# A change to a kernel

A Trainium2 kernel in raw Bass. Each change is traced through the code before it is run; then its result is given, and at the end why.

## The inputs

From the reference program:

~~~python
kernel_name = 'mk_gnn_preln_d2_gnn_r32_da72ae'
_drawn_inputs = setup_inputs
def setup_inputs(seed: int=0):
    np.random.seed(seed)
    _w = jnp.asarray
    def _rec_inputs():
        import jax
        import jax.numpy as jnp
        _gk = jax.random.key(seed)
        x = -0.0002928 + 1 * jax.random.normal(jax.random.fold_in(_gk, 1), (256, 512), jnp.float32)
        src = jax.random.randint(jax.random.fold_in(_gk, 2), (8192,), 0, 256, jnp.int32)
        dst = jax.random.randint(jax.random.fold_in(_gk, 3), (8192,), 0, 256, jnp.int32)
        _o = jnp.argsort(dst, stable=True)
        src = src[_o]
        dst = dst[_o]
        return (x, src, dst)
    x, src, dst = _rec_inputs()
    def _L0_gnn_setup():
        import jax, jax.numpy as jnp
        import numpy as np
        N = 256
        D = 512
        E = 8192
        STEPS = 3
        key = jax.random.key(seed)
        k1, k2, k3 = jax.random.split(key, 3)
        x = jax.random.normal(k1, (N, D), dtype=jnp.float32)
        edge_index = jax.random.randint(k2, (2, E), 0, N, dtype=jnp.int32)
        W = jax.random.normal(k3, (D, D), dtype=jnp.float32) / np.sqrt(D)
        b = jnp.zeros((D,), dtype=jnp.float32)
        diffusion_weights = jnp.ones((STEPS + 1,), dtype=jnp.float32) / (STEPS + 1)
        return {'x': x, 'edge_index': edge_index, 'W': W, 'b': b, 'diffusion_weights': diffusion_weights}
    _L0_gnn_all = _L0_gnn_setup()
    _L0_gnn_in = {k: v for k, v in _L0_gnn_all.items() if k in ('W', 'b', 'diffusion_weights')}
    del _L0_gnn_all
    def _L1_gnn_setup():
        import jax, jax.numpy as jnp
        import numpy as np
        NUM_NODES = 256
        NUM_EDGES = 8192
        IN_C = 512
        OUT_C = 512
        key = jax.random.key(seed)
        k1, k2, k3, k4 = jax.random.split(key, 4)
        x = jax.random.normal(k1, (NUM_NODES, IN_C), dtype=jnp.float32)
        edge_index = jax.random.randint(k2, (2, NUM_EDGES), 0, NUM_NODES, dtype=jnp.int64)
        W = jax.random.normal(k3, (OUT_C, IN_C), dtype=jnp.float32) * (1.0 / np.sqrt(IN_C))
        b = jax.random.normal(k4, (OUT_C,), dtype=jnp.float32) * 0.01
        return {'x': x, 'edge_index': edge_index, 'W': W, 'b': b}
    _L1_gnn_all = _L1_gnn_setup()
    _L1_gnn_in = {k: v for k, v in _L1_gnn_all.items() if k in ('W', 'b')}
    del _L1_gnn_all
    return {'x': x, 'src': src, 'dst': dst, 'L0_gnn_W': _L0_gnn_in['W'], 'L0_gnn_b': _L0_gnn_in['b'], 'L0_gnn_diffusion_weights': _L0_gnn_in['diffusion_weights'], 'L1_gnn_W': _L1_gnn_in['W'], 'L1_gnn_b': _L1_gnn_in['b']}
def setup_inputs(seed=0):
    import zlib
    import numpy as np
    out = dict(_drawn_inputs(seed))
    spreads = {'L0_gnn_b': (0.0, 0.1), 'L0_gnn_diffusion_weights': (0.25, 0.6)}
    factors = {'L1_gnn_b': 6.683}
    for name, (base, spread) in spreads.items():
        noise = np.random.default_rng([zlib.crc32(name.encode()), seed]).standard_normal(out[name].shape)
        drawn = base * np.exp(spread * noise) if base else spread * noise
        out[name] = jnp.asarray(drawn.astype(out[name].dtype))
    for name, factor in factors.items():
        out[name] = (out[name] * factor).astype(out[name].dtype)
    return out
~~~

## The kernel

This version passes the check below. Parts that the changes do not touch are left out, as marked.

~~~python
from contextlib import ExitStack
import concourse.bass as bass
from concourse import mybir
F32 = mybir.dt.float32
BF16 = mybir.dt.bfloat16
FP16 = mybir.dt.float16
FP8 = mybir.dt.float8e5
I32 = mybir.dt.int32
U16 = mybir.dt.uint16
ALU = mybir.AluOpType
ACT = mybir.ActivationFunctionType
P = 128
EPS = 1e-5
def gnn_kernel(nc: bass.Bass, x, src, dst, w0, b0, dw, w1, b1, out):
    N, D = x.shape
    E = src.shape[0]
    NB = N // P
    DB = D // P
    CH = E // P
    BATCH = 8
    NBATCH = CH // BATCH
    GROUP_OF = [0, 0, 0, 1, 1, 1, 2, 2]
    NG = GROUP_OF[-1] + 1
    FOLD = 4096.0
    ONE8, FOLD8 = 60.0, 108.0
    ROUND = 1.5 * 2.0 ** 23 * FOLD
# ... lines 27 to 35 stand in the diff
    with ExitStack() as ctx:
        def sb(name, shape, dt):
            return ctx.enter_context(nc.sbuf_tensor(name, shape, dt))
        def sem(name):
            return ctx.enter_context(nc.semaphore(name))
        bank = [ctx.enter_context(nc.psum_tensor(f"bank{i}", [P, 512], F32)) for i in range(8)]
        count_ps = [bank[0], bank[1], bank[0]]
        h0T_ps = [bank[2], bank[3]]
        h_ps = [bank[4], bank[5]]
# ... lines 45 to 47 left out
        small_ps = bank[3]
        z0_ps = bank[2]
        z1_ps = [bank[0], bank[1]]
        w1T_ps = [bank[2], bank[3]]
# ... lines 52 to 54 left out
        x_sb = sb("x_sb", [P, NB, D], F32)
        w0_sb = sb("w0_sb", [P, DB, D], F32)
        w1_sb = sb("w1_sb", [P, DB, D], F32)
        b0_row = sb("b0_row", [P, D], F32)
        b1_row = sb("b1_row", [P, D], F32)
        dw_sb = sb("dw_sb", [P, 4], F32)
        iota_lo = sb("iota_lo", [P, SB], U16)
        iota_hi = sb("iota_hi", [P, SA, 2], U16)
        ident = sb("ident", [P, P], F32)
        ident_bf = sb("ident_bf", [P, P], BF16)
        eye = sb("eye", [P, NB, N], BF16)
        ones = sb("ones", [P, 1], BF16)
        eps = sb("eps", [P, 1], F32)
        field = sb("field", [P, 4, CH, 2], U16)
        parity = sb("parity", [P, 2, CH, 2], U16)
        upper = sb("upper", [P, CH, 2], BF16)
        byte_s = sb("byte_s", [P, CH, 2], BF16)
        shift_d = sb("shift_d", [P, CH, 2], BF16)
        byte_d = sb("byte_d", [P, CH, 2], BF16)
        hi_s = sb("hi_s", [P, CH, SA, 2], BF16)
        lo_s = sb("lo_s", [P, CH, SB], BF16)
        lov_s = sb("lov_s", [P, CH, SB], BF16)
        hi_d = sb("hi_d", [P, CH, TA, 2], BF16)
        lo_d = sb("lo_d", [P, CH, TB], BF16)
        lov_d = sb("lov_d", [P, CH, TB], BF16)
        hot_s = sb("hot_s", [P, CH, N // 2], U16)
        hot_d = sb("hot_d", [P, CH, P // 2], U16)
        rounded = sb("rounded", [P, NG, N], F32)
        low = sb("low", [P, N], BF16)
# ... lines 84 to 100 stand in the diff
        poly = sb("poly", [P, NB, N], F32)
        deg = sb("deg", [P, NB], F32)
        droot = sb("droot", [P, NB], F32)
        dinv = sb("dinv", [P, NB], F32)
        dpart = sb("dpart", [P, 3, NB], BF16)
# ... lines 106 to 130 stand in the diff
        rest = sb("rest", [P, NB, D], F32)
        o_sb = sb("o_sb", [P, NB, D], F32)
        src_in, dst_in, dw_in, b0_in, b1_in = (sem(n) for n in ("src_in", "dst_in", "dw_in", "b0_in", "b1_in"))
        x_in = [sem(f"x_in{m}") for m in range(NB)]
        w0_in = [sem(f"w0_in{k}") for k in range(2)]
        w1_in = sem("w1_in")
        iota_ok, ident_ok, eye_ok, const_ok = (sem(n) for n in ("iota_ok", "ident_ok", "eye_ok", "const_ok"))
        zero_ok, identb_ok = sem("zero_ok"), sem("identb_ok")
        own_low, own_high = sem("own_low"), sem("own_high")
        fields_ok, bytes_ok, halves_ok, lov_ok = (sem(n) for n in ("fields_ok", "bytes_ok", "halves_ok", "lov_ok"))
# ... lines 141 to 159 stand in the diff
        def _(sp):
            sp.dma_start(idx[:, 0, :], src.rearrange("(p c) -> p c", p=P)).then_inc(src_in, 16)
            for m in range(NB):
                sp.dma_start(x_sb[:, m, :], x[m * P:(m + 1) * P, :]).then_inc(x_in[m], 16)
# ... lines 164 to 166 left out
            sp.dma_start(b0_row[:], b0.rearrange("(a d) -> a d", a=1).broadcast_to([P, D])).then_inc(b0_in, 16)
            sp.dma_start(w1_sb[:], w1.rearrange("(k p) n -> p k n", p=P)).then_inc(w1_in, 16)
            sp.dma_start(b1_row[:], b1.rearrange("(a d) -> a d", a=1).broadcast_to([P, D])).then_inc(b1_in, 16)
            for m in range(NB):
                for c in range(2):
                    sp.wait_ge(o_ok, 2 * m + c + 1)
                    sp.dma_start(out[m * P:(m + 1) * P, c * HALF:(c + 1) * HALF],
                                 o_sb[:, m, c * HALF:(c + 1) * HALF]).then_inc(stored, 16)
            sp.wait_ge(stored, 16 * 2 * NB)
        @block.gpsimd
        def _(pool):
# ... lines 178 to 183 left out
            pool.iota(iota_hi[:], [[1, SA], [0, 2]], base=0, channel_multiplier=0,
                      allow_small_or_imprecise_dtypes=True).then_inc(iota_ok, 1)
            pool.memset(ident[:], 0.0).then_inc(zero_ok, 1)
            pool.memset(eye[:], 0.0).then_inc(zero_ok, 1)
            pool.memset(ones[:], 1.0).then_inc(const_ok, 1)
            pool.memset(eps[:], EPS).then_inc(const_ok, 1)
            pool.wait_ge(zero_ok, 3)
            pool.affine_select(ident[:], ident[:], pattern=[[1, P]], compare_op=ALU.not_equal, fill=1.0,
# ... lines 192 to 197 stand in the diff
            act.dma_start(dw_sb[:], dw.rearrange("(a d) -> a d", a=1).broadcast_to([P, 4])).then_inc(dw_in, 16)
            act.preload_act_table(ACT.Sqrt)
# ... lines 200 to 254 stand in the diff
                act.activation(gT[:, c], g_ps[c][:, 0:N], ACT.Copy).then_inc(gT_act, 1)
            take_w1(3)
            for m in range(NB):
                act.activation(x1[:, m], u[:, m], ACT.Copy, scale=einv[:, m:m + 1]).then_inc(x1_ok, 1)
        @block.vector
        def _(dve):
            halves = idx[:].bitcast(U16).rearrange("p s (c t) -> p s c t", t=2)
            def low_half(s):
                return halves[:, s, :, 0:1].broadcast_to([P, CH, 2])
# ... lines 264 to 274 stand in the diff
            dve.tensor_scalar(parity[:, 0], low_half(0), 1, None, ALU.bitwise_and)
            field_of(0, 0, 5, SA - 1)
            field_of(1, 0, 1, SB - 1)
            dve.wait_ge(dst_in, 16)
            dve.tensor_scalar(parity[:, 1], low_half(1), 1, None, ALU.bitwise_and).then_inc(parity_ok, 1)
            field_of(2, 1, 4, TA - 1)
            field_of(3, 1, 1, TB - 1)
            dve.tensor_scalar(upper[:], low_half(1), float(P), FOLD8 - ONE8, ALU.is_ge, ALU.mult).then_inc(fields_ok, 1)
# ... lines 283 to 305 stand in the diff
                i0 = hi[:, c].rearrange("p c a (n t) -> p c a n t", n=1).broadcast_to([P, BATCH, na, nb // 2, 2])
# ... lines 307 to 313 stand in the diff
                dve.wait_ge(rounded_ok, g + 1)
                v = count_ps[g][:, 0:N]
                if g == 0:
                    dve.tensor_scalar(flags[:, g, 1], v, FOLD, None, ALU.is_ge)
                    dve.scalar_tensor_tensor(flags[:, g, 0], rounded[:, g], ROUND, v, ALU.subtract,
                                             ALU.not_equal).then_inc(decoded, 1)
                    return
                dve.wait_ge(decoded, g)
                dve.scalar_tensor_tensor(low[:], rounded[:, g], ROUND, v, ALU.subtract,
                                         ALU.not_equal).then_inc(low_ok, 1)
# ... lines 324 to 371 stand in the diff
                                         accum_out=rowsum[:, m:m + 1]).then_inc(adj_ok, 1)
            dve.wait_ge(adj_ok, NB)
            dve.tensor_scalar(deg256[:], rowsum[:], 1.0, 1.0 / SCALE, ALU.max, ALU.mult).then_inc(deg256_ok, 1)
# ... lines 375 to 395 stand in the diff
                dve.scalar_tensor_tensor(em[:, 1, m], m2_ps[m][:, 0:N], einv[:, m:m + 1], em[:, 0, m], ALU.mult,
                                         ALU.subtract).then_inc(emlo_ok, 1)
            dve.wait_ge(dws_ok, 1)
            for m in range(NB):
# ... lines 400 to 487 stand in the diff
                                         ALU.add).then_inc(rest_ok, 1)
            for m in range(NB):
                dve.wait_ge(rest_ok, m + 1)
                for c in range(2):
                    cols = slice(c * HALF, (c + 1) * HALF)
                    dve.wait_ge(o_done, 2 * m + c + 1)
                    dve.scalar_tensor_tensor(o_sb[:, m, cols], o_ps[m][c][:, 0:HALF], dout[:, m:m + 1], rest[:, m, cols],
                                             ALU.mult, ALU.add).then_inc(o_ok, 1)
        @block.tensor
        def _(pe):
            def cols(m):
                return slice(m * P, (m + 1) * P)
# ... lines 500 to 502 left out
            for _ in range(WARMUP):
                pe.matmul(sym_ps[0][:, 0:P], ident_bf[:], ident_bf[:], start=True, stop=True)
            def turn_h0(m):
                pe.wait_ge(h0_ok, m + 1)
                for k in range(DB):
                    last = pe.transpose(h0T_ps[m][:, cols(k)], h0[:, m, cols(k)], ident[:])
                last.then_inc(h0T_done, 1)
# ... lines 510 to 520 stand in the diff
            def times_w0(m, k):
                if k == 0:
                    pe.wait_ge(h0T_ok, m + 1)
                pe.wait_ge(w0_in[k // 2], 16)
                mm = pe.matmul(h_ps[m][:, :], h0T[:, m, k], w0_sb[:, k], start=(k == 0), stop=(k == DB - 1))
                if k == DB - 1:
                    mm.then_inc(hw_done, 1)
            def count(b):
                g = GROUP_OF[b]
                first, final = b == GROUP_OF.index(g), b == NBATCH - 1 - GROUP_OF[::-1].index(g)
                pe.wait_ge(hot_ok, b + 1)
                if first and g >= 2:
                    pe.wait_ge(decoded, g - 1)
                for c in range(b * BATCH, (b + 1) * BATCH):
                    mm = pe.matmul(count_ps[g][:, 0:N], hot_d8[:, c, :], hot_s8[:, c, :],
# ... lines 536 to 550 stand in the diff
                for k in range(NB):
                    last = pe.matmul(sym_ps[m][:, cols(k)], of[:, k, cols(m)], ident_bf[:],
                                     start=False, stop=(final and k == NB - 1))
                return last
            pe.wait_ge(decoded, NG - 1)
            for m in range(NB):
                add_both(m, prior, True, False)
            times_w0(1, 0)
            pe.wait_ge(own_low, 1)
            pe.wait_ge(own_high, 1)
            for m in range(NB):
                add_both(m, own[:], False, True).then_inc(sym_done, 1)
            times_w0(1, 1)
            pe.wait_ge(adj_ok, NB)
# ... lines 565 to 571 stand in the diff
            times_w0(1, 2)
            for m in range(NB):
                for k in range(NB):
                    pe.wait_ge(emhi_ok, k + 1)
                    pe.matmul(m3_ps[m][:, 0:N], adj[:, k, cols(m)], em[:, 0, k], start=(k == 0), stop=False)
                    pe.wait_ge(emlo_ok, k + 1)
                    mm = pe.matmul(m3_ps[m][:, 0:N], adj[:, k, cols(m)], em[:, 1, k], start=False, stop=(k == NB - 1))
                mm.then_inc(m3_done, 1)
# ... lines 580 to 585 stand in the diff
            mm.then_inc(deg_done, 1)
            for k in range(NB):
                pe.wait_ge(poly_ok, k + 1)
                pe.wait_ge(hw_ok, k + 1)
                mm = pe.matmul(z0_ps[:, :], poly[:, k, cols(0)], hw[:, k], start=(k == 0), stop=(k == NB - 1))
            mm.then_inc(z_done, 1)
            for c in range(2):
                for k in range(NB):
                    mm = pe.matmul(z1_ps[c][:, 0:HALF], poly[:, k, cols(1)], hw[:, k, c * HALF:(c + 1) * HALF],
                                   start=(k == 0), stop=(k == NB - 1))
                mm.then_inc(z_done, 1)
# ... lines 597 to 605 stand in the diff
                    for part, ready in ((0, h1hi_ok), (1, h1lo_ok)):
                        if c % 2 == 0:
                            pe.wait_ge(ready, 2 * k + c // 2 + 1)
                        mm = pe.matmul(g_ps[c][:, 0:N], h1[:, part, k, cols(c)], loop[:, k],
# ... lines 610 to 619 stand in the diff
                mm = pe.matmul(o_ps[m][c][:, 0:HALF], gT[:, k, cols(m)], w1T[:, k, c * HALF:(c + 1) * HALF],
                               start=(k == 0), stop=(k == DB - 1))
                if k == DB - 1:
                    mm.then_inc(o_done, 1)
            for k in range(DB):
                pe.wait_ge((gT_act, gT_dve)[k % 2], k // 2 + 1)
                pe.wait_ge(w1T_ok, k + 1)
# ... lines 627 to 647 left out
~~~

## The check

Each version is built for the chip and then run in the instruction-level simulator with its race detector on. The run must end, and the outputs must be finite and agree with the reference within bounds. A version can fail by a data race, a semaphore race, a deadlock, NaN or inf, wrong values, a read of memory that it has not written, or a refusal by the build. The simulator fills memory that was never written with NaN and refuses most reads of bytes that still belong to an earlier tile.

## Change 1, to the kernel above

~~~diff
--- before.py
+++ after.py
@@ -27,9 +27,8 @@
     assert NB == 2 and len(GROUP_OF) == NBATCH
     assert max(GROUP_OF.count(g) for g in range(NG)) * BATCH * P < FOLD
     assert GROUP_OF.count(NG - 1) * BATCH * P <= FOLD / 2
-    PARTS = 2
     HALF = D // 2
-    WARMUP = 60
+    WARMUP = 50
     SCALE = 256.0
     SA, SB = 8, 16
     TA, TB = 8, 8
@@ -84,17 +83,22 @@
         flags = sb("flags", [P, NG - 1, NB, N], BF16)
         prior = flags[:, NG - 2]
         own = sb("own", [P, NB, N], BF16)
-        prior_loop = sb("prior_loop", [P, NB, N], BF16)
+        prior_eye = sb("prior_eye", [P, NB, N], BF16)
+        total = sb("total", [P, NB, N], BF16)
+        absent = sb("absent", [P, NB, N], BF16)
         loop = sb("loop", [P, NB, N], BF16)
         adj = sb("adj", [P, NB, N], BF16)
         rowsum = sb("rowsum", [P, NB], F32)
         deg256 = sb("deg256", [P, NB], F32)
         e256 = sb("e256", [P, NB], F32)
+        e_hi = sb("e_hi", [P, NB], FP16)
+        e_lo = sb("e_lo", [P, NB], F32)
         einv = sb("einv", [P, NB], F32)
         ea = sb("ea", [P, 2, NB, N], FP16)
         em = sb("em", [P, 2, NB, N], FP16)
         w0deg = sb("w0deg", [P, NB], F32)
         dws = sb("dws", [P, 2], F32)
+        eye_w0 = sb("eye_w0", [P, NB, N], F32)
         adj_w1 = sb("adj_w1", [P, NB, N], F32)
         poly_a = sb("poly_a", [P, NB, N], F32)
         poly_b = sb("poly_b", [P, NB, N], F32)
@@ -106,25 +110,27 @@
         drest = sb("drest", [P, 2, NB], F32)
         rowsq = sb("rowsq", [P, NB], F32)
         dscale = sb("dscale", [P, NB], F32)
+        dscaled = sb("dscaled", [P, NB], F32)
         dbias = sb("dbias", [P, NB], F32)
         igain = sb("igain", [P, NB], F32)
         dout = sb("dout", [P, NB], F32)
-        bsum = sb("bsum", [P, NB], F32)
         beta = sb("beta", [P, NB], F32)
-        stat0_sb = sb("stat0_sb", [P, NB, 6], F32)
-        stat1_sb = sb("stat1_sb", [P, NB, 2, 6], F32)
-        mv = sb("mv", [P, 2, NB, 2], F32)
+        scratch = sb("scratch", [P, 5, D], F32)
+        negmean = sb("negmean", [P, 2, NB], F32)
+        sumsq = sb("sumsq", [P, 2, NB], F32)
         std = sb("std", [P, NB], F32)
         rstd = sb("rstd", [P, NB], F32)
+        usum = sb("usum", [P, 1], F32)
+        stat1_sb = sb("stat1_sb", [P, 2, 6], F32)
+        mv = sb("mv", [P, 2], F32)
         gain = sb("gain", [P, NB], F32)
-        shift = sb("shift", [P, 2, NB], F32)
         h0 = sb("h0", [P, NB, D], F32)
         h0T = sb("h0T", [P, NB, DB, P], F32)
         w1T = sb("w1T", [P, DB, D], F32)
         hw = sb("hw", [P, NB, D], F32)
         xd = sb("xd", [P, NB, D], F32)
         u = sb("u", [P, NB, D], F32)
-        y = sb("y", [P, NB, D], F32)
+        centred = sb("centred", [P, NB, D], F32)
         h1 = sb("h1", [P, 2, NB, D], FP16)
         gT = sb("gT", [P, DB, N], F32)
         x1 = sb("x1", [P, NB, D], F32)
@@ -141,19 +147,24 @@
         parity_ok, act_bytes = sem("parity_ok"), sem("act_bytes")
         hot_ok = sem("hot_ok")
         counted, rounded_ok, decoded, low_ok = (sem(n) for n in ("counted", "rounded_ok", "decoded", "low_ok"))
-        stat0, mv0, std0, rstd0, shift0, h0_ok = (sem(n) for n in ("stat0", "mv0", "std0", "rstd0", "shift0", "h0_ok"))
+        negmean0, sumsq0, std0, rstd0, h0_ok = (sem(n) for n in ("negmean0", "sumsq0", "std0", "rstd0", "h0_ok"))
         h0T_done, h0T_ok, w1T_done, w1T_ok = (sem(n) for n in ("h0T_done", "h0T_ok", "w1T_done", "w1T_ok"))
         hw_done, hw_ok = sem("hw_done"), sem("hw_ok")
-        sym_done, adj_ok, loop_ok, deg256_ok, e256_ok = (sem(n) for n in ("sym_done", "adj_ok", "loop_ok", "deg256_ok", "e256_ok"))
+        sym_done, adj_ok, deg256_ok, e256_ok, ehi_ok, elo_ok = (
+            sem(n) for n in ("sym_done", "adj_ok", "deg256_ok", "e256_ok", "ehi_ok", "elo_ok"))
+        eahi_act = sem("eahi_act")
+        prior_eye_ok, total_ok, absent_ok, loop_ok = (
+            sem(n) for n in ("prior_eye_ok", "total_ok", "absent_ok", "loop_ok"))
         eahi_ok, ealo_ok, einv_ok, m2_done, emhi_ok, emlo_ok, m3_done = (
             sem(n) for n in ("eahi_ok", "ealo_ok", "einv_ok", "m2_done", "emhi_ok", "emlo_ok", "m3_done"))
-        adjw_ok, polya_ok, polyb_ok, poly_ok, w0deg_ok, dws_ok, xd_ok = (
-            sem(n) for n in ("adjw_ok", "polya_ok", "polyb_ok", "poly_ok", "w0deg_ok", "dws_ok", "xd_ok"))
-        deg_done, deg_ok, droot_ok, dinv_ok, dpart_ok, beta_done, beta_ok, dscale_ok, rowsq_ok = (
-            sem(n) for n in ("deg_done", "deg_ok", "droot_ok", "dinv_ok", "dpart_ok", "beta_done", "beta_ok", "dscale_ok", "rowsq_ok"))
-        z_done, u_ok, stat1, mv1, igain_ok, gain_ok, shift1 = (
-            sem(n) for n in ("z_done", "u_ok", "stat1", "mv1", "igain_ok", "gain_ok", "shift1"))
-        y_ok, h1hi_ok, h1lo_ok, g_done, gT_act, gT_dve = (sem(n) for n in ("y_ok", "h1hi_ok", "h1lo_ok", "g_done", "gT_act", "gT_dve"))
+        eyew_ok, adjw_ok, polya_ok, polyb_ok, poly_ok, w0deg_ok, dws_ok, xd_ok = (
+            sem(n) for n in ("eyew_ok", "adjw_ok", "polya_ok", "polyb_ok", "poly_ok", "w0deg_ok", "dws_ok", "xd_ok"))
+        deg_done, deg_ok, droot_ok, dinv_ok, dpart_ok, beta_done, beta_ok, dscale_ok, rowsq_ok, dbias_ok, dout_ok = (
+            sem(n) for n in ("deg_done", "deg_ok", "droot_ok", "dinv_ok", "dpart_ok", "beta_done", "beta_ok",
+                             "dscale_ok", "rowsq_ok", "dbias_ok", "dout_ok"))
+        z_done, u_ok, negmean1, sumsq1, stat1, mv1, igain_ok, gain_ok = (
+            sem(n) for n in ("z_done", "u_ok", "negmean1", "sumsq1", "stat1", "mv1", "igain_ok", "gain_ok"))
+        centred_ok, h1hi_ok, h1lo_ok, g_done, gT_act, gT_dve = (sem(n) for n in ("centred_ok", "h1hi_ok", "h1lo_ok", "g_done", "gT_act", "gT_dve"))
         x1_ok, rest_ok, o_done, o_ok, stored = (sem(n) for n in ("x1_ok", "rest_ok", "o_done", "o_ok", "stored"))
         block = ctx.enter_context(nc.Block())
         @block.sync
@@ -192,6 +203,35 @@
                                base=0, channel_multiplier=-1).then_inc(ident_ok, 1)
             pool.affine_select(eye[:], eye[:], pattern=[[-P, NB], [1, N]], compare_op=ALU.not_equal, fill=1.0,
                                base=0, channel_multiplier=-1).then_inc(eye_ok, 1)
+            pool.wait_ge(eye_ok, 1)
+            pool.wait_ge(decoded, NG - 1)
+            pool.tensor_tensor(prior_eye[:], prior, eye[:], ALU.add).then_inc(prior_eye_ok, 1)
+            pool.wait_ge(prior_eye_ok, 1)
+            pool.wait_ge(own_low, 1)
+            pool.wait_ge(own_high, 1)
+            pool.tensor_tensor(total[:], own[:], prior_eye[:], ALU.add).then_inc(total_ok, 1)
+            for m in range(NB):
+                pool.wait_ge(eyew_ok, m + 1)
+                pool.wait_ge(adjw_ok, m + 1)
+                pool.tensor_tensor(poly_a[:, m], eye_w0[:, m], adj_w1[:, m], ALU.add).then_inc(polya_ok, 1)
+            pool.tensor_tensor(rowsq[:], rowsum[:], rowsum[:], ALU.mult).then_inc(rowsq_ok, 1)
+            pool.wait_ge(deg_ok, 1)
+            pool.tensor_scalar(dscale[:], deg[:], SCALE ** -2, None, ALU.mult).then_inc(dscale_ok, 1)
+            pool.wait_ge(rowsq_ok, 1)
+            pool.wait_ge(dscale_ok, 1)
+            pool.tensor_scalar(dscaled[:], dscale[:], 1.0 / D, None, ALU.mult)
+            pool.tensor_tensor(dbias[:], rowsq[:], dscale[:], ALU.mult).then_inc(dbias_ok, 1)
+            pool.wait_ge(dbias_ok, 1)
+            pool.tensor_scalar(dbias[:], dbias[:], EPS, None, ALU.mult).then_inc(dbias_ok, 1)
+            pool.wait_ge(dinv_ok, 1)
+            pool.tensor_copy(dpart[:, 0], dinv[:]).then_inc(dpart_ok, 1)
+            pool.tensor_scalar(dout[:], dinv[:], 1.0 / SCALE, None, ALU.mult).then_inc(dout_ok, 1)
+            pool.wait_ge(dpart_ok, 1)
+            pool.tensor_tensor(drest[:, 0], dinv[:], dpart[:, 0], ALU.subtract).then_inc(dpart_ok, 1)
+            pool.wait_ge(dpart_ok, 2)
+            pool.tensor_copy(dpart[:, 1], drest[:, 0]).then_inc(dpart_ok, 1)
+            pool.wait_ge(dpart_ok, 3)
+            pool.tensor_tensor(dpart[:, 2], drest[:, 0], dpart[:, 1], ALU.subtract).then_inc(dpart_ok, 1)
         @block.scalar
         def _(act):
             act.dma_start(idx[:, 1, :], dst.rearrange("(p c) -> p c", p=P)).then_inc(dst_in, 16)
@@ -200,55 +240,83 @@
             act.wait_ge(parity_ok, 1)
             act.activation(shift_d[:], parity[:, 1], ACT.Copy, scale=255.0, bias=1.0).then_inc(act_bytes, 1)
             act.activation(byte_s[:], parity[:, 0], ACT.Copy, scale=255.0 * ONE8, bias=ONE8).then_inc(act_bytes, 1)
-            act.wait_ge(const_ok, 2)
-            for m in range(NB):
-                act.wait_ge(mv0, m + 1)
-                act.activation(std[:, m:m + 1], mv[:, 0, m, 1:2], ACT.Sqrt, bias=eps[:, 0:1]).then_inc(std0, 1)
-            for m in range(NB):
-                act.wait_ge(shift0, m + 1)
-                act.activation(h0[:, m], x_sb[:, m], ACT.Relu, scale=rstd[:, m:m + 1],
-                               bias=shift[:, 0, m:m + 1]).then_inc(h0_ok, 1)
-            for m in range(NB):
+            def centre0(m):
+                act.wait_ge(x_in[m], 16)
+                act.activation(scratch[:, m], x_sb[:, m], ACT.Copy, scale=-1.0 / D,
+                               accum_out=negmean[:, 0, m:m + 1]).then_inc(negmean0, 1)
+                act.wait_ge(negmean0, m + 1)
+                act.activation(h0[:, m], x_sb[:, m], ACT.Relu, bias=negmean[:, 0, m:m + 1]).then_inc(h0_ok, 1)
+            def deviation0(m):
+                act.activation(scratch[:, NB + m], x_sb[:, m], ACT.Square, bias=negmean[:, 0, m:m + 1],
+                               accum_out=sumsq[:, 0, m:m + 1]).then_inc(sumsq0, 1)
+            def take_h0(m):
                 act.wait_ge(h0T_done, m + 1)
                 act.activation(h0T[:, m].rearrange("p k n -> p (k n)"), h0T_ps[m][:, :], ACT.Copy).then_inc(h0T_ok, 1)
+            centre0(0)
+            take_h0(0)
+            centre0(1)
+            take_h0(1)
+            for m in range(NB):
+                deviation0(m)
+            act.wait_ge(sumsq0, NB)
+            act.wait_ge(const_ok, 2)
+            act.activation(std[:], sumsq[:, 0], ACT.Sqrt, scale=1.0 / D, bias=eps[:, 0:1]).then_inc(std0, 1)
+            def take_w1(k):
+                act.wait_ge(w1T_done, k + 1)
+                act.activation(w1T[:, k], w1T_ps[k % 2][:, :], ACT.Copy).then_inc(w1T_ok, 1)
             for g in range(NG - 1):
                 act.wait_ge(counted, g + 1)
                 act.activation(rounded[:, g], count_ps[g][:, 0:N], ACT.Copy, bias=ROUND).then_inc(rounded_ok, 1)
+            take_w1(0)
+            take_w1(1)
             act.wait_ge(rounded_ok, NG)
             act.activation(own[:, 1], rounded[:, NG - 1], ACT.Copy, bias=-ROUND).then_inc(own_high, 1)
             act.wait_ge(dw_in, 16)
-            for m in range(NB):
-                act.wait_ge(adj_ok, m + 1)
-                act.activation(adj_w1[:, m], adj[:, m], ACT.Copy, scale=dw_sb[:, 1:2]).then_inc(adjw_ok, 1)
+            act.wait_ge(adj_ok, 1)
+            act.activation(adj_w1[:, 0], adj[:, 0], ACT.Copy, scale=dw_sb[:, 1:2]).then_inc(adjw_ok, 1)
+            act.wait_ge(adj_ok, NB)
+            act.activation(w0deg[:], rowsum[:], ACT.Copy, scale=dw_sb[:, 0:1]).then_inc(w0deg_ok, 1)
+            act.wait_ge(e256_ok, 1)
+            act.activation(ea[:, 0, 1], adj[:, 1], ACT.Copy, scale=e256[:, 1:2]).then_inc(eahi_act, 1)
+            act.wait_ge(eye_ok, 1)
+            act.wait_ge(w0deg_ok, 1)
+            act.activation(eye_w0[:, 0], eye[:, 0], ACT.Copy, scale=w0deg[:, 0:1]).then_inc(eyew_ok, 1)
+            act.activation(adj_w1[:, 1], adj[:, 1], ACT.Copy, scale=dw_sb[:, 1:2]).then_inc(adjw_ok, 1)
+            act.activation(eye_w0[:, 1], eye[:, 1], ACT.Copy, scale=w0deg[:, 1:2]).then_inc(eyew_ok, 1)
             for m in range(NB):
                 act.wait_ge(m2_done, m + 1)
                 act.wait_ge(einv_ok, 1)
                 act.activation(em[:, 0, m], m2_ps[m][:, 0:N], ACT.Copy, scale=einv[:, m:m + 1]).then_inc(emhi_ok, 1)
-            for m in range(NB):
-                act.activation(xd[:, m], x_sb[:, m], ACT.Copy, scale=rowsum[:, m:m + 1]).then_inc(xd_ok, 1)
+            act.wait_ge(total_ok, 1)
+            act.activation(absent[:], total[:], ACT.Relu, scale=-1.0, bias=1.0).then_inc(absent_ok, 1)
+            act.wait_ge(absent_ok, 1)
+            act.activation(loop[:], absent[:], ACT.Copy, scale=-1.0, bias=1.0).then_inc(loop_ok, 1)
             act.wait_ge(deg_ok, 1)
             act.activation(droot[:], deg[:], ACT.Sqrt).then_inc(droot_ok, 1)
-            def root(m):
-                act.wait_ge(mv1, m + 1)
-                act.wait_ge(dscale_ok, 2)
-                act.activation(igain[:, m:m + 1], mv[:, 1, m, 1:2], ACT.Sqrt, scale=dscale[:, m:m + 1],
-                               bias=dbias[:, m:m + 1]).then_inc(igain_ok, 1)
+            for m in range(NB):
+                act.activation(xd[:, m], x_sb[:, m], ACT.Copy, scale=rowsum[:, m:m + 1]).then_inc(xd_ok, 1)
             def value(m, c):
                 half = slice(c * HALF, (c + 1) * HALF)
-                act.wait_ge(shift1, m + 1)
-                act.activation(h1[:, 0, m, half], u[:, m, half], ACT.Relu, scale=gain[:, m:m + 1],
-                               bias=shift[:, 1, m:m + 1]).then_inc(h1hi_ok, 1)
-            def take_w1(k):
-                act.wait_ge(w1T_done, k + 1)
-                act.activation(w1T[:, k], w1T_ps[k % 2][:, :], ACT.Copy).then_inc(w1T_ok, 1)
-            root(0)
+                act.wait_ge(gain_ok, m + 1)
+                act.wait_ge(centred_ok, 2 * m + c + 1)
+                act.activation(h1[:, 0, m, half], centred[:, m, half], ACT.Copy,
+                               scale=gain[:, m:m + 1]).then_inc(h1hi_ok, 1)
+            act.wait_ge(u_ok, 1)
+            act.activation(negmean[:, 1, 0:1], usum[:], ACT.Copy, scale=-1.0 / D).then_inc(negmean1, 1)
+            act.wait_ge(negmean1, 1)
+            act.activation(scratch[:, 2 * NB], u[:, 0], ACT.Square, bias=negmean[:, 1, 0:1],
+                           accum_out=sumsq[:, 1, 0:1]).then_inc(sumsq1, 1)
+            act.wait_ge(dbias_ok, 2)
+            act.wait_ge(sumsq1, 1)
+            act.activation(igain[:, 0:1], sumsq[:, 1, 0:1], ACT.Sqrt, scale=dscaled[:, 0:1],
+                           bias=dbias[:, 0:1]).then_inc(igain_ok, 1)
             value(0, 0)
             value(0, 1)
-            take_w1(0)
-            root(1)
+            act.wait_ge(mv1, 1)
+            act.activation(igain[:, 1:2], mv[:, 1:2], ACT.Sqrt, scale=dscale[:, 1:2],
+                           bias=dbias[:, 1:2]).then_inc(igain_ok, 1)
             value(1, 0)
             value(1, 1)
-            take_w1(1)
             take_w1(2)
             for c in (0, 2):
                 act.wait_ge(g_done, c + 1)
@@ -264,11 +332,10 @@
             def field_of(f, s, shift_by, mask):
                 return dve.tensor_scalar(field[:, f], low_half(s), shift_by, mask,
                                          ALU.logical_shift_right, ALU.bitwise_and)
-            CP = CH // PARTS
             def paired(ap, n):
-                return ap.rearrange("p c (a t) -> p c a t", a=1).broadcast_to([P, CP, n, 2])
+                return ap.rearrange("p c (a t) -> p c a t", a=1).broadcast_to([P, CH, n, 2])
             def shared(ap, n):
-                return ap.rearrange("p (c n) t -> p c n t", c=1).broadcast_to([P, CP, n, 2])
+                return ap.rearrange("p (c n) t -> p c n t", c=1).broadcast_to([P, CH, n, 2])
             def in_pairs(ap):
                 return ap.rearrange("p c (n t) -> p c n t", t=2)
             dve.wait_ge(src_in, 16)
@@ -283,23 +350,20 @@
             dve.wait_ge(fields_ok, 1)
             dve.wait_ge(iota_ok, 2)
             lo_table = iota_lo[:].rearrange("p (n t) -> p n t", t=2)
-            def prepare(part):
-                c = slice(part * CP, (part + 1) * CP)
-                dve.tensor_tensor(in_pairs(lo_d[:, c]), shared(lo_table[:, 0:TB // 2], TB // 2),
-                                  paired(field[:, 3, c], TB // 2), ALU.is_equal)
-                dve.tensor_tensor(in_pairs(lo_s[:, c]), shared(lo_table, SB // 2),
-                                  paired(field[:, 1, c], SB // 2), ALU.is_equal).then_inc(halves_ok, 1)
-                if part == 0:
-                    dve.wait_ge(act_bytes, 1)
-                    dve.scalar_tensor_tensor(byte_d[:], upper[:], ONE8, shift_d[:], ALU.add, ALU.mult).then_inc(bytes_ok, 1)
-                dve.tensor_tensor(hi_d[:, c], shared(iota_hi[:], TA), paired(field[:, 2, c], TA), ALU.is_equal)
-                dve.tensor_tensor(hi_s[:, c], shared(iota_hi[:], SA), paired(field[:, 0, c], SA), ALU.is_equal)
-                dve.wait_ge(halves_ok, part + 1)
-                dve.wait_ge(bytes_ok, 1)
-                dve.tensor_tensor(in_pairs(lov_d[:, c]), in_pairs(lo_d[:, c]), paired(byte_d[:, c], TB // 2), ALU.mult)
-                dve.wait_ge(act_bytes, 2)
-                dve.tensor_tensor(in_pairs(lov_s[:, c]), in_pairs(lo_s[:, c]), paired(byte_s[:, c], SB // 2),
-                                  ALU.mult).then_inc(lov_ok, 1)
+            dve.tensor_tensor(in_pairs(lo_d[:]), shared(lo_table[:, 0:TB // 2], TB // 2),
+                              paired(field[:, 3], TB // 2), ALU.is_equal)
+            dve.tensor_tensor(in_pairs(lo_s[:]), shared(lo_table, SB // 2),
+                              paired(field[:, 1], SB // 2), ALU.is_equal).then_inc(halves_ok, 1)
+            dve.wait_ge(act_bytes, 1)
+            dve.scalar_tensor_tensor(byte_d[:], upper[:], ONE8, shift_d[:], ALU.add, ALU.mult).then_inc(bytes_ok, 1)
+            dve.tensor_tensor(hi_d[:], shared(iota_hi[:], TA), paired(field[:, 2], TA), ALU.is_equal)
+            dve.tensor_tensor(hi_s[:], shared(iota_hi[:], SA), paired(field[:, 0], SA), ALU.is_equal)
+            dve.wait_ge(halves_ok, 1)
+            dve.wait_ge(bytes_ok, 1)
+            dve.tensor_tensor(in_pairs(lov_d[:]), in_pairs(lo_d[:]), paired(byte_d[:], TB // 2), ALU.mult)
+            dve.wait_ge(act_bytes, 2)
+            dve.tensor_tensor(in_pairs(lov_s[:]), in_pairs(lo_s[:]), paired(byte_s[:], SB // 2),
+                              ALU.mult).then_inc(lov_ok, 1)
             def expand(hot, hi, lov, na, nb, b):
                 c = slice(b * BATCH, (b + 1) * BATCH)
                 o = hot[:, c].rearrange("p c (a n t) -> p c a n t", a=na, t=2)
@@ -307,7 +371,6 @@
                 i1 = lov[:, c].rearrange("p c (a n t) -> p c a n t", a=1, t=2).broadcast_to([P, BATCH, na, nb // 2, 2])
                 return dve.tensor_tensor(o, i0, i1, ALU.mult)
             def batch(b):
-                dve.wait_ge(lov_ok, b * BATCH // CP + 1)
                 expand(hot_d, hi_d, lov_d, TA, TB, b)
                 expand(hot_s, hi_s, lov_s, SA, SB, b).then_inc(hot_ok, 1)
             def decode(g):
@@ -324,48 +387,28 @@
                 dve.scalar_tensor_tensor(flags[:, g, 1], v, FOLD, flags[:, g - 1, 1], ALU.is_ge, ALU.max)
                 dve.wait_ge(low_ok, g)
                 dve.tensor_tensor(flags[:, g, 0], low[:], flags[:, g - 1, 0], ALU.max).then_inc(decoded, 1)
-            def norm_stats0(m):
-                dve.wait_ge(x_in[m], 16)
-                dve.bn_stats(stat0_sb[:, m], x_sb[:, m]).then_inc(stat0, 1)
-            def norm_mean0(m):
-                dve.wait_ge(stat0, m + 1)
-                dve.bn_aggr(mv[:, 0, m], stat0_sb[:, m]).then_inc(mv0, 1)
-            prepare(0)
-            batch(0)
-            norm_stats0(0)
-            norm_stats0(1)
-            norm_mean0(0)
-            norm_mean0(1)
-            batch(1)
-            dve.wait_ge(std0, NB)
-            dve.reciprocal(rstd[:], std[:]).then_inc(rstd0, 1)
-            dve.wait_ge(rstd0, 1)
-            for m in range(NB):
-                dve.scalar_tensor_tensor(shift[:, 0, m:m + 1], mv[:, 0, m, 0:1], -1.0, rstd[:, m:m + 1],
-                                         ALU.mult, ALU.mult).then_inc(shift0, 1)
-            batch(2)
-            batch(3)
-            prepare(1)
             def take_hw(m):
-                if m == 0:
-                    dve.wait_ge(b0_in, 16)
+                dve.wait_ge(b0_in, 16)
+                dve.wait_ge(rstd0, 1)
                 dve.wait_ge(hw_done, m + 1)
-                dve.tensor_tensor(hw[:, m], h_ps[m][:, :], b0_row[:], ALU.add).then_inc(hw_ok, 1)
-            for b in range(4, NBATCH - 1):
+                dve.scalar_tensor_tensor(hw[:, m], h_ps[m][:, :], rstd[:, m:m + 1], b0_row[:], ALU.mult,
+                                         ALU.add).then_inc(hw_ok, 1)
+            dve.wait_ge(lov_ok, 1)
+            for b in range(5):
                 batch(b)
             decode(0)
-            batch(NBATCH - 1)
+            for b in range(5, NBATCH):
+                batch(b)
             decode(1)
-            dve.wait_ge(eye_ok, 1)
-            dve.wait_ge(decoded, NG - 1)
-            dve.tensor_tensor(prior_loop[:], prior, eye[:], ALU.max)
-            take_hw(0)
             v = count_ps[NG - 1][:, 0:N]
             dve.wait_ge(counted, NG)
             dve.tensor_scalar(rounded[:, NG - 1], v, ROUND, None, ALU.add).then_inc(rounded_ok, 1)
             dve.wait_ge(rounded_ok, NG)
             dve.scalar_tensor_tensor(own[:, 0], rounded[:, NG - 1], ROUND, v, ALU.subtract,
                                      ALU.not_equal).then_inc(own_low, 1)
+            dve.wait_ge(std0, 1)
+            dve.reciprocal(rstd[:], std[:]).then_inc(rstd0, 1)
+            dve.wait_ge(eye_ok, 1)
             for m in range(NB):
                 dve.wait_ge(sym_done, m + 1)
                 dve.scalar_tensor_tensor(adj[:, m], sym_ps[m][:, 0:N], 1.0, eye[:, m], ALU.min, ALU.add,
@@ -375,21 +418,17 @@
             dve.wait_ge(deg256_ok, 1)
             dve.reciprocal(e256[:], deg256[:]).then_inc(e256_ok, 1)
             dve.wait_ge(e256_ok, 1)
-            for m in range(NB):
-                dve.tensor_scalar(ea[:, 0, m], adj[:, m], e256[:, m:m + 1], None, ALU.mult).then_inc(eahi_ok, 1)
-            for m in range(NB):
-                dve.wait_ge(eahi_ok, m + 1)
-                dve.scalar_tensor_tensor(ea[:, 1, m], adj[:, m], e256[:, m:m + 1], ea[:, 0, m], ALU.mult,
-                                         ALU.subtract).then_inc(ealo_ok, 1)
+            dve.tensor_copy(e_hi[:], e256[:]).then_inc(ehi_ok, 1)
+            dve.tensor_scalar(ea[:, 0, 0], adj[:, 0], e256[:, 0:1], None, ALU.mult).then_inc(eahi_ok, 1)
+            dve.wait_ge(ehi_ok, 1)
+            dve.tensor_tensor(e_lo[:], e256[:], e_hi[:], ALU.subtract).then_inc(elo_ok, 1)
+            dve.wait_ge(elo_ok, 1)
+            for m in range(NB):
+                dve.tensor_scalar(ea[:, 1, m], adj[:, m], e_lo[:, m:m + 1], None, ALU.mult).then_inc(ealo_ok, 1)
             dve.tensor_scalar(einv[:], e256[:], 1.0 / SCALE, None, ALU.mult).then_inc(einv_ok, 1)
             dve.wait_ge(dw_in, 16)
-            dve.tensor_scalar(w0deg[:], rowsum[:], dw_sb[:, 0:1], None, ALU.mult).then_inc(w0deg_ok, 1)
             dve.tensor_scalar(dws[:], dw_sb[:, 2:4], 1.0 / SCALE, None, ALU.mult).then_inc(dws_ok, 1)
-            dve.wait_ge(w0deg_ok, 1)
-            for m in range(NB):
-                dve.wait_ge(adjw_ok, m + 1)
-                dve.scalar_tensor_tensor(poly_a[:, m], eye[:, m], w0deg[:, m:m + 1], adj_w1[:, m], ALU.mult,
-                                         ALU.add).then_inc(polya_ok, 1)
+            take_hw(0)
             for m in range(NB):
                 dve.wait_ge(emhi_ok, m + 1)
                 dve.wait_ge(einv_ok, 1)
@@ -400,88 +439,65 @@
                 dve.wait_ge(polya_ok, m + 1)
                 dve.scalar_tensor_tensor(poly_b[:, m], m2_ps[m][:, 0:N], dws[:, 0:1], poly_a[:, m], ALU.mult,
                                          ALU.add).then_inc(polyb_ok, 1)
-            dve.wait_ge(own_high, 1)
-            dve.scalar_tensor_tensor(loop[:], own[:], 1.0, prior_loop[:], ALU.min, ALU.max).then_inc(loop_ok, 1)
+            dve.wait_ge(deg_done, 1)
+            dve.tensor_scalar(deg[:], small_ps[:, 0:NB], 1e-30, None, ALU.max).then_inc(deg_ok, 1)
             for m in range(NB):
                 dve.wait_ge(m3_done, m + 1)
                 dve.wait_ge(polyb_ok, m + 1)
                 dve.scalar_tensor_tensor(poly[:, m], m3_ps[m][:, 0:N], dws[:, 1:2], poly_b[:, m], ALU.mult,
                                          ALU.add).then_inc(poly_ok, 1)
             take_hw(1)
-            dve.wait_ge(deg_done, 1)
-            dve.tensor_scalar(deg[:], small_ps[:, 0:NB], 1e-30, None, ALU.max).then_inc(deg_ok, 1)
-            dve.tensor_tensor(rowsq[:], rowsum[:], rowsum[:], ALU.mult).then_inc(rowsq_ok, 1)
-            dve.wait_ge(deg_ok, 1)
-            dve.tensor_scalar(dscale[:], deg[:], SCALE ** -2, None, ALU.mult).then_inc(dscale_ok, 1)
             dve.wait_ge(droot_ok, 1)
             dve.reciprocal(dinv[:], droot[:]).then_inc(dinv_ok, 1)
-            dve.wait_ge(dinv_ok, 1)
-            dve.tensor_copy(dpart[:, 0], dinv[:]).then_inc(dpart_ok, 1)
-            dve.wait_ge(rowsq_ok, 1)
-            dve.wait_ge(dscale_ok, 1)
-            dve.scalar_tensor_tensor(dbias[:], rowsq[:], EPS, dscale[:], ALU.mult, ALU.mult).then_inc(dscale_ok, 1)
-            dve.wait_ge(dpart_ok, 1)
-            dve.tensor_tensor(drest[:, 0], dinv[:], dpart[:, 0], ALU.subtract).then_inc(dpart_ok, 1)
-            dve.tensor_scalar(dout[:], dinv[:], 1.0 / SCALE, None, ALU.mult)
-            dve.wait_ge(dpart_ok, 2)
-            dve.tensor_copy(dpart[:, 1], drest[:, 0]).then_inc(dpart_ok, 1)
-            dve.wait_ge(dpart_ok, 3)
-            dve.tensor_tensor(dpart[:, 2], drest[:, 0], dpart[:, 1], ALU.subtract).then_inc(dpart_ok, 1)
-            def join(part, m, cols, z):
-                dve.wait_ge(z_done, part + 1)
-                dve.wait_ge(xd_ok, m + 1)
-                dve.scalar_tensor_tensor(u[:, m, cols], z, 0.0, xd[:, m, cols], ALU.max, ALU.add).then_inc(u_ok, 1)
-            def norm_stats1(part, m, c, cols):
-                dve.wait_ge(u_ok, part + 1)
-                dve.bn_stats(stat1_sb[:, m, c], u[:, m, cols]).then_inc(stat1, 1)
             def norm_gain1(m):
                 dve.wait_ge(igain_ok, m + 1)
                 dve.reciprocal(gain[:, m:m + 1], igain[:, m:m + 1]).then_inc(gain_ok, 1)
-                dve.wait_ge(gain_ok, m + 1)
-                dve.scalar_tensor_tensor(shift[:, 1, m:m + 1], mv[:, 1, m, 0:1], -1.0, gain[:, m:m + 1],
-                                         ALU.mult, ALU.mult).then_inc(shift1, 1)
-            def whole(m, c):
+            def centre(m, c, mean, op):
                 cols = slice(c * HALF, (c + 1) * HALF)
-                dve.wait_ge(shift1, m + 1)
-                dve.tensor_scalar(y[:, m, cols], u[:, m, cols], gain[:, m:m + 1], shift[:, 1, m:m + 1], ALU.mult,
-                                  ALU.add).then_inc(y_ok, 1)
+                dve.tensor_scalar(centred[:, m, cols], u[:, m, cols], mean, 0.0, op, ALU.max).then_inc(centred_ok, 1)
             def remainder(m, c):
                 cols = slice(c * HALF, (c + 1) * HALF)
-                dve.wait_ge(y_ok, 2 * m + c + 1)
+                dve.wait_ge(gain_ok, m + 1)
+                dve.wait_ge(centred_ok, 2 * m + c + 1)
                 dve.wait_ge(h1hi_ok, 2 * m + c + 1)
-                dve.scalar_tensor_tensor(h1[:, 1, m, cols], y[:, m, cols], 0.0, h1[:, 0, m, cols], ALU.max,
-                                         ALU.subtract).then_inc(h1lo_ok, 1)
-            first, second, both = slice(0, HALF), slice(HALF, D), slice(0, D)
-            join(0, 0, both, z0_ps[:, :])
-            norm_stats1(0, 0, 0, both)
-            dve.wait_ge(stat1, 1)
-            dve.bn_aggr(mv[:, 1, 0], stat1_sb[:, 0, 0]).then_inc(mv1, 1)
-            join(1, 1, first, z1_ps[0][:, 0:HALF])
+                dve.scalar_tensor_tensor(h1[:, 1, m, cols], centred[:, m, cols], gain[:, m:m + 1], h1[:, 0, m, cols],
+                                         ALU.mult, ALU.subtract).then_inc(h1lo_ok, 1)
+            dve.wait_ge(z_done, 1)
+            dve.wait_ge(xd_ok, 1)
+            dve.scalar_tensor_tensor(u[:, 0], z0_ps[:, :], 0.0, xd[:, 0], ALU.max, ALU.add,
+                                     accum_out=usum[:]).then_inc(u_ok, 1)
+            dve.wait_ge(xd_ok, 2)
+            def join(c):
+                cols = slice(c * HALF, (c + 1) * HALF)
+                dve.wait_ge(z_done, c + 2)
+                dve.scalar_tensor_tensor(u[:, 1, cols], z1_ps[c][:, 0:HALF], 0.0, xd[:, 1, cols], ALU.max,
+                                         ALU.add).then_inc(u_ok, 1)
+                dve.wait_ge(u_ok, c + 2)
+                dve.bn_stats(stat1_sb[:, c], u[:, 1, cols]).then_inc(stat1, 1)
+            dve.wait_ge(negmean1, 1)
+            centre(0, 0, negmean[:, 1, 0:1], ALU.add)
+            join(0)
+            centre(0, 1, negmean[:, 1, 0:1], ALU.add)
             norm_gain1(0)
-            norm_stats1(1, 1, 0, first)
-            whole(0, 0)
-            whole(0, 1)
-            join(2, 1, second, z1_ps[1][:, 0:HALF])
-            norm_stats1(2, 1, 1, second)
-            dve.wait_ge(stat1, 3)
-            dve.bn_aggr(mv[:, 1, 1], stat1_sb[:, 1]).then_inc(mv1, 1)
+            join(1)
+            dve.wait_ge(stat1, 2)
+            dve.bn_aggr(mv[:], stat1_sb[:]).then_inc(mv1, 1)
             remainder(0, 0)
+            dve.wait_ge(mv1, 1)
+            centre(1, 0, mv[:, 0:1], ALU.subtract)
             norm_gain1(1)
-            whole(1, 0)
-            whole(1, 1)
+            centre(1, 1, mv[:, 0:1], ALU.subtract)
             remainder(0, 1)
             remainder(1, 0)
             remainder(1, 1)
-            dve.wait_ge(beta_done, 1)
-            sums = small_ps[:, 16:16 + 3 * NB].rearrange("p (m t) -> p m t", t=3)
-            dve.tensor_reduce(bsum[:], sums, mybir.AxisListType.X, ALU.add).then_inc(beta_ok, 1)
             for c in (1, 3):
                 dve.wait_ge(g_done, c + 1)
                 dve.tensor_copy(gT[:, c], g_ps[c][:, 0:N]).then_inc(gT_dve, 1)
+            dve.wait_ge(beta_done, 1)
+            dve.tensor_tensor(beta[:], small_ps[:, 16:16 + NB], dinv[:], ALU.mult).then_inc(beta_ok, 1)
+            dve.wait_ge(b1_in, 16)
             dve.wait_ge(beta_ok, 1)
-            dve.tensor_tensor(beta[:], bsum[:], dinv[:], ALU.mult).then_inc(beta_ok, 1)
-            dve.wait_ge(b1_in, 16)
-            dve.wait_ge(beta_ok, 2)
+            dve.wait_ge(dout_ok, 1)
             for m in range(NB):
                 dve.wait_ge(x1_ok, m + 1)
                 dve.scalar_tensor_tensor(rest[:, m], b1_row[:], beta[:, m:m + 1], x1[:, m], ALU.mult,
@@ -510,11 +526,13 @@
             def turn_w1(k):
                 if k == 0:
                     pe.wait_ge(w1_in, 16)
+                    pe.wait_ge(h0T_ok, 1)
+                elif k == 1:
+                    pe.wait_ge(h0T_ok, 2)
+                elif k == 2:
                     pe.wait_ge(u_ok, 1)
-                elif k == 1:
+                else:
                     pe.wait_ge(beta_ok, 1)
-                else:
-                    pe.wait_ge(w1T_ok, k - 1)
                 for o in range(DB):
                     last = pe.transpose(w1T_ps[k % 2][:, cols(o)], w1_sb[:, o, cols(k)], ident[:])
                 last.then_inc(w1T_done, 1)
@@ -536,15 +554,22 @@
                                    start=(first and c == b * BATCH), stop=(final and c == (b + 1) * BATCH - 1))
                 if final:
                     mm.then_inc(counted, 1)
+            pe.wait_ge(ident_ok, 1)
+            turn_h0(0)
+            times_w0(0, 0)
+            turn_h0(1)
+            times_w0(0, 1)
             count(0)
             count(1)
-            pe.wait_ge(ident_ok, 1)
-            turn_h0(0)
-            turn_h0(1)
-            for b in range(2, 6):
-                count(b)
-                times_w0(0, b - 2)
+            times_w0(0, 2)
+            count(2)
+            count(3)
+            times_w0(0, 3)
+            count(4)
+            count(5)
+            turn_w1(0)
             count(6)
+            turn_w1(1)
             count(7)
             def add_both(m, of, first, final):
                 pe.matmul(sym_ps[m][:, 0:N], ident_bf[:], of[:, m], start=first, stop=False)
@@ -565,7 +590,10 @@
             for m in range(NB):
                 for part, ready in ((0, eahi_ok), (1, ealo_ok)):
                     for k in range(NB):
-                        pe.wait_ge(ready, k + 1)
+                        if part == 0 and k == 1:
+                            pe.wait_ge(eahi_act, 1)
+                        else:
+                            pe.wait_ge(ready, k + 1)
                         mm = pe.matmul(m2_ps[m][:, 0:N], adj[:, k, cols(m)], ea[:, part, k],
                                        start=(part == 0 and k == 0), stop=(part == 1 and k == NB - 1))
                 mm.then_inc(m2_done, 1)
@@ -580,6 +608,7 @@
             times_w0(1, 3)
             pe.wait_ge(loop_ok, 1)
             pe.wait_ge(const_ok, 1)
+            pe.wait_ge(w1T_ok, 2)
             for m in range(NB):
                 for k in range(NB):
                     mm = pe.matmul(small_ps[:, m:m + 1], loop[:, k, cols(m)], ones[:], start=(k == 0), stop=(k == NB - 1))
@@ -597,9 +626,10 @@
                 if c == 0:
                     pe.wait_ge(dpart_ok, 4)
                     for m in range(NB):
-                        for k in range(NB):
-                            mm = pe.matmul(small_ps[:, 16 + 3 * m:19 + 3 * m], loop[:, k, cols(m)],
-                                           dpart[:, :, k], start=(k == 0), stop=(k == NB - 1))
+                        for t in range(3):
+                            for k in range(NB):
+                                mm = pe.matmul(small_ps[:, 16 + m:17 + m], loop[:, k, cols(m)], dpart[:, t, k:k + 1],
+                                               start=(t == 0 and k == 0), stop=(t == 2 and k == NB - 1))
                     mm.then_inc(beta_done, 1)
             def gather(k):
                 for c in range(DB):
@@ -610,10 +640,8 @@
                                        start=(k == 0 and part == 0), stop=(k == NB - 1 and part == 1))
                     if k == NB - 1:
                         mm.then_inc(g_done, 1)
-            turn_w1(0)
-            turn_w1(1)
+            turn_w1(2)
             gather(0)
-            turn_w1(2)
             gather(1)
             turn_w1(3)
             def times_w1(m, k, c):
~~~

### Trace

1. Inventory, in diff order.
 - Constants: `PARTS` removed, `WARMUP` 60 to 50.
 - Buffers: `prior_loop`, `y`, `shift`, `bsum`, `stat0_sb` go. `prior_eye`, `total`, `absent`, `e_hi`, `e_lo`, `eye_w0`, `dscaled`, `scratch`, `negmean`, `sumsq`, `usum`, `centred` arrive; `mv` and `stat1_sb` shrink.
 - Semaphores: renamed, added and removed to match.
 - Pool: takes `prior_eye`, `total`, `poly_a`, `rowsq`, `dscale`, `dbias`, `dpart`, `dout`.
 - ACT: takes the first norm, `w0deg`, half of `ea`, `absent`/`loop`, the row-0 statistics of the second norm, and w1 evacuations 0 and 1 early.
 - DVE: one-part prepare, `rstd` folded into `take_hw`, centred second norm, `beta` in one product.
 - PE: h0 work first, `turn_w1` guards changed (banks 2, 3), m2 waits split, beta into `small_ps` columns 16 and 17.

2. First norm. `centre0(m)` writes `negmean[:, 0, m]` as the row sum of -x/D, waits `negmean0 >= m+1`, then writes h0 = relu(x - mean). `deviation0` squares into `sumsq`; `act.wait_ge(sumsq0, NB)` precedes the root with scale 1/D and bias `eps`, itself behind `const_ok >= 2`. The scale is positive, so relu(rstd·(x-mean)) = rstd·relu(x-mean), and `take_hw` multiplies by `rstd[:, m:m+1]` before adding b0. `dve.wait_ge(rstd0, 1)` covers that read. The algebra holds. An ACTIVATE's accumulator output adds fp32 results over the free dim, as the Trainium skill's ScalarE tables page states. Scratch indices are 0 to 4 of 5.

3. Early PE order: can it cycle? `turn_h0(0)` needs `h0_ok` 1; `times_w0(0,0)` needs `h0T_ok` 1, from `take_h0(0)`, which follows `centre0(0)` on ACT. Row 1 repeats this. ACT before that needs only `parity_ok`. Count 2 raises `counted` 1; ACT rounds; DVE has built batches 0 to 4 and decodes 0. Batches 5 to 7 follow. Count 5 raises `counted` 2 from `hot_ok` 6. Count 6 needs `hot_ok` 7 and `decoded` 1. `turn_w1(0)` and `turn_w1(1)` need `h0T_ok` 1 and 2, long met. Count 7 raises `counted` 3; DVE rounds; ACT then passes `rounded_ok` 3. No cycle. DVE's increment of `rounded_ok` follows its wait for 2 in `decode(1)`, so the mixed increments have a fixed order.

4. Banks 2 and 3. `turn_w1(0)` overwrites `h0T_ps[0]` after `h0T_ok` 1; `turn_w1(1)` overwrites bank 3 after 2. Do deg and z0 overwrite unread w1T? `pe.wait_ge(w1T_ok, 2)` sits before the deg matmuls, so both are evacuated. `turn_w1(2)` into bank 2 waits `u_ok` 1, the DVE read of `z0_ps`. `turn_w1(3)` into bank 3 waits `beta_ok` 1, raised by the DVE read of `small_ps`. That read comes after DVE's gT copies, which need `g_done` 4 from `gather(1)`, issued before `turn_w1(3)`. Ordered and acyclic.

5. Banks of `sym_ps`, `m2_ps`, `m3_ps`, `g_ps`, `o_ps` are left out. Their lines are unchanged, but the old `loop_ok` came after `poly_b`'s m2 reads and now does not. That would matter only if m2 shared bank 3 with deg; the printed lines do not show it. The later `take_hw(0)` reads bank 4, while `times_w0(1, k)` writes bank 5.

6. Prepare as one part: CH = 64. `lo_d` and `lo_s` come before `halves_ok` 1, `byte_d` before `bytes_ok` 1, `lov_d` and `lov_s` after both plus `act_bytes` 2. The batches follow `dve.wait_ge(lov_ok, 1)`, which also comes after `hi_d` and `hi_s` in FIFO order. Closed.

7. Loop flags. Pool waits `decoded` 2, then `prior_eye_ok` 1, `own_low`, `own_high`. `total` is a nonnegative sum, so `absent` = relu(1-total) is 1 only at total 0, and `loop` = 1-absent is 0 or 1. This equals the old min/max. ACT waits `total_ok` and `absent_ok`. Pool touches SBUF only.

8. m2. adj holds 0, 1 or 2, so fp16(adj·e256) = adj·e_hi, and the remainder is adj·e_lo. k=0 of part 0 waits `eahi_ok` 1 and k=1 waits `eahi_act` 1; part 1 waits `ealo_ok` k+1 with two increments. ACT's half waits `e256_ok`. All counts are met.

9. `poly_a`: ACT writes `adj_w1[0]`, `w0deg`, `eye_w0[0]`, `adj_w1[1]`, `eye_w0[1]`; Pool waits both counters at m+1. `rowsq` reads `rowsum`: `adjw_ok` 2 follows ACT's `adj_ok` 2, which covers it. DVE waits `polya_ok`.

10. Degree chain. DVE reads deg after `deg_done`; PE reaches it after m3, `loop_ok` and `w1T_ok`, none needing `poly`. Pool: `dscale_ok`, then `dscaled` without an increment, then `dbias` twice with a wait of 1 between. Is ACT's read of `dscaled` ordered? ACT waits `dbias_ok` 2. Pool is per-core FIFO and completes an instruction when all eight cores finish, so the last `dbias` implies `dscaled` landed. `dpart` counts 1, 2, 3, 4, each waited; PE waits 4.

11. Beta: six matmuls per column, start only at t=0, k=0. The second column's start clears the bank's bits, but column 16 is finished and its data stays. `small_ps[:, 16:16 + NB]` times `dinv` has one PSUM input. One `beta_ok` increment meets both waits for 1.

12. Second norm. DVE raises `u_ok` 1 with `usum`; ACT makes `negmean1`, then `sumsq1`, then `igain` 0 from `dscaled` = dscale/D. DVE centres (0,0), joins z1 half 0, centres (0,1), then waits `igain_ok` 1, which needs no later DVE work. `join(1)` needs `z_done` 3, past `dpart_ok` 4, already produced through `dinv_ok`. `remainder(0,0)` needs `h1hi_ok` 1: gain 1 and centred 1 exist. `centre(1,0)` follows `mv1`. `norm_gain1(1)` needs `igain_ok` 2, which ACT reaches after `value(0,1)`, with `centred_ok` 2 already raised. `centred_ok` then goes to 3 and 4, and `h1lo_ok` runs in the order `gather` expects. gain is positive, so factoring it out of the relu is exact algebra.

13. Tail: `dout_ok` covers DVE's read of Pool's `dout`. ACT's x1 reads of u[:,1] follow `mv1`. Growth is about 14 KiB, mostly `scratch`, on small buffers.

14. Nothing found fails. The riskiest new access is the early w1 transpose sharing banks with deg and z0, closed by `pe.wait_ge(w1T_ok, 2)`. Remaining doubt lies in the unseen bank lists. The forecast is a pass.

Verdict before the run: it passes the check (chance of passing: 84 in 100).

### Result

The version passed the check.

## Why change 1 passed

A near version failed with a data race:

~~~text
RaceCondition: Single-core race (core 0)
READ(eye) without proper synchronization with prior op WRITE(eye) which is Pool instruction #15, but this READ is only synchronized with Pool instructions through #14.
Prior Instruction I-86 :  PL TensorScalarAffineSelect out=[dt.bfloat16@eye_set:[[512, 128], [1, 512]]] in=[R[Pool_val_1065353216_87], dt.bfloat16@eye_set:[[512, 128], [1, 512]]] base=0 pattern=[[-128, 2], [1, 256]] channel_multiplier=-1 compare_op=AluOpType.not_equal fill_value=nan  update:S[eye_ok]++1
[cut]
~~~

From that version to this one:

~~~diff
--- before.py
+++ after.py
@@ -262,7 +262,12 @@
             act.wait_ge(const_ok, 2)
             act.activation(std[:], sumsq[:, 0], ACT.Sqrt, scale=1.0 / D, bias=eps[:, 0:1]).then_inc(std0, 1)
+            def take_w1(k):
+                act.wait_ge(w1T_done, k + 1)
+                act.activation(w1T[:, k], w1T_ps[k % 2][:, :], ACT.Copy).then_inc(w1T_ok, 1)
             for g in range(NG - 1):
                 act.wait_ge(counted, g + 1)
                 act.activation(rounded[:, g], count_ps[g][:, 0:N], ACT.Copy, bias=ROUND).then_inc(rounded_ok, 1)
+            take_w1(0)
+            take_w1(1)
             act.wait_ge(rounded_ok, NG)
             act.activation(own[:, 1], rounded[:, NG - 1], ACT.Copy, bias=-ROUND).then_inc(own_high, 1)
@@ -274,4 +279,5 @@
             act.wait_ge(e256_ok, 1)
             act.activation(ea[:, 0, 1], adj[:, 1], ACT.Copy, scale=e256[:, 1:2]).then_inc(eahi_act, 1)
+            act.wait_ge(eye_ok, 1)
             act.wait_ge(w0deg_ok, 1)
             act.activation(eye_w0[:, 0], eye[:, 0], ACT.Copy, scale=w0deg[:, 0:1]).then_inc(eyew_ok, 1)
@@ -296,9 +302,4 @@
                 act.activation(h1[:, 0, m, half], centred[:, m, half], ACT.Copy,
                                scale=gain[:, m:m + 1]).then_inc(h1hi_ok, 1)
-            def take_w1(k):
-                act.wait_ge(w1T_done, k + 1)
-                act.activation(w1T[:, k], w1T_ps[k % 2][:, :], ACT.Copy).then_inc(w1T_ok, 1)
-            take_w1(0)
-            take_w1(1)
             act.wait_ge(u_ok, 1)
             act.activation(negmean[:, 1, 0:1], usum[:], ACT.Copy, scale=-1.0 / D).then_inc(negmean1, 1)
@@ -408,4 +409,5 @@
             dve.wait_ge(std0, 1)
             dve.reciprocal(rstd[:], std[:]).then_inc(rstd0, 1)
+            dve.wait_ge(eye_ok, 1)
             for m in range(NB):
                 dve.wait_ge(sym_done, m + 1)
~~~

Moving the loop flags to Pool and ACT deleted the old DVE `dve.wait_ge(eye_ok, 1)` that stood before the `prior_loop` max, yet two engines besides Pool read `eye`: DVE in the `adj` write and, newly, ACT in `eye_w0`. Each has its own wait now: `dve.wait_ge(eye_ok, 1)` before the `adj` loop and `act.wait_ge(eye_ok, 1)` before `eye_w0`.

The near version lacked both. Its message says the read of `eye` was ordered only through Pool #14, while #15, I-86, writes `eye` and raises `eye_ok`. Likely #14 is the `ident` select, reached through PE's `ident_ok` wait and `sym_done`. The message as printed does not name the reader; likely it is DVE's `adj` write, which precedes `adj_ok`, and so ACT's read. The rule is the message's: a read must be synchronised with the prior write.

The near version also placed `take_w1(0)` and `take_w1(1)` behind ACT's `act.wait_ge(deg_ok, 1)`, while PE's `pe.wait_ge(w1T_ok, 2)` precedes the matmuls that lead to `deg_ok`. By the printed code that is a cycle (not run: the race was reported). Both calls now stand before the `own_high` write, so it is gone.

On a chip. No chip run of this version is shown, and a pass in the simulator leaves that open.

The trace in hindsight. The forecast was right, but the trace did not close the place where the near version broke: no step names `eye_ok`. Step 9 lists the writes of `eye_w0` without asking who orders their read of `eye`, and the `adj` write's read of `eye` is not tested.

Step 3's "ACT before that needs only `parity_ok`" holds for what stands ahead of `centre0(0)`, but the step leaves out that call's own waits, `x_in[0]` for 16 and `negmean0` for 1. No cycle follows from these.

Step 6 is false in placing `lov_d` after `act_bytes` 2: only `lov_s` follows that wait. `lov_d` reads `byte_d`, not `byte_s`, so nothing breaks. Step 1's "half of `ea`" is one block of its four, `ea[:, 0, 1]`.

Step 4 rightly relies on `pe.wait_ge(w1T_ok, 2)`, but no step follows that wait back to ACT's position of `take_w1`. Step 5 rested on left-out bank lists; the simulator run found no conflict there, which settles it for the simulator only.

To carry over. When a change moves a computation to another engine and takes its semaphore wait along, check each remaining reader of the same constant on the old engine and on any new one for its own wait. When an evacuation gains a new waiter, check that its place in its engine's queue does not depend on that waiter.
